# A change to a kernel

A Trainium2 kernel in raw Bass. Each change is traced through the code before it is run; then its result is given, and at the end why.

## The inputs

From the reference program:

~~~python
kernel_name = 'mk_gnn_ffn_d4_gnn_r8_38f386'
~~~

The reference program's inputs, by name, type and shape:

~~~text
x: float32 [6250, 256]
src: int32 [100000]
dst: int32 [100000]
edge_weight: float32 [100000]
L0_ffn_gate_w: float32 [256, 8]
L0_ffn_gate_b: float32 [8]
L0_ffn_w1: float32 [8, 256, 1024]
L0_ffn_b1: float32 [8, 1024]
L0_ffn_w2: float32 [8, 1024, 256]
L0_ffn_b2: float32 [8, 256]
L1_gnn_W: float32 [256, 256]
L1_gnn_a_left: float32 [8, 32]
L1_gnn_a_right: float32 [8, 32]
L1_ffn_weight: float32 [256, 256]
L1_ffn_bias: float32 [256]
L2_gnn_W: float32 [256, 256]
L2_gnn_b: float32 [256]
L2_gnn_bn_w: float32 [256]
L2_gnn_bn_b: float32 [256]
L2_ffn_gate_w: float32 [256, 8]
L2_ffn_gate_b: float32 [8]
L2_ffn_W1: float32 [8, 256, 512]
L2_ffn_b1: float32 [8, 512]
L2_ffn_W2: float32 [8, 512, 256]
L2_ffn_b2: float32 [8, 256]
L3_gnn_W_gcn: float32 [256, 64]
L3_gnn_b_gcn: float32 [64]
L3_gnn_g0: float32 [64]
L3_gnn_beta0: float32 [64]
L3_gnn_W1: float32 [64, 256]
L3_gnn_a_src1: float32 [4, 64]
L3_gnn_a_dst1: float32 [4, 64]
L3_gnn_b1: float32 [256]
L3_gnn_g1: float32 [256]
L3_gnn_beta1: float32 [256]
L3_gnn_W2: float32 [256, 256]
L3_gnn_a_src2: float32 [4, 64]
L3_gnn_a_dst2: float32 [4, 64]
L3_gnn_b2: float32 [256]
L3_gnn_g2: float32 [256]
L3_gnn_beta2: float32 [256]
L3_ffn_Wg: float32 [256, 8]
L3_ffn_bg: float32 [8]
L3_ffn_W1: float32 [8, 256, 512]
L3_ffn_b1: float32 [8, 512]
L3_ffn_W2: float32 [8, 512, 256]
L3_ffn_b2: float32 [8, 256]
~~~

## The kernel

This version passes the check below. Parts that the changes do not touch are left out, as marked.

~~~python
import numpy as np
import concourse.bass as bass
from concourse import mybir
from contextlib import ExitStack
F32 = mybir.dt.float32
BF16 = mybir.dt.bfloat16
I32 = mybir.dt.int32
ALU = mybir.AluOpType
ACT = mybir.ActivationFunctionType
AX = mybir.AxisListType
DVE, PE, ACTE = mybir.EngineType.DVE, mybir.EngineType.PE, mybir.EngineType.Activation
P = 128
# ... lines 13 to 15 left out
NP = NT * P
LAST = N_NODES - (NT - 1) * P
J = 14
CH = P * J
NC = -(-N_EDGES // CH)
EP = NC * CH
LC = N_EDGES - (NC - 1) * CH
LP, LR = divmod(LC, J)
# ... lines 24 to 26 left out
assert LR > 0 and NC <= P and NT % GROUP == 0
class Phase:
    def __init__(self, nc, name):
        self.nc, self.name, self.stack, self.sems = nc, f"{name}_{nc.next_id()}", ExitStack(), []
    def __enter__(self):
        return self
    def __exit__(self, *failed):
        self.stack.close()
        if failed[0] is None:
            self.nc.clear_and_free_semaphores(self.sems)
            self.nc.all_engine_barrier()
    def sb(self, name, shape, dt=F32):
        return self.stack.enter_context(self.nc.sbuf_tensor(f"{self.name}_{name}", shape, dt))
    def ps(self, name, shape, dt=F32):
        return self.stack.enter_context(self.nc.psum_tensor(f"{self.name}_{name}", shape, dt))
    def sem(self, name):
        self.sems.append(self.nc.alloc_semaphore(f"{self.name}_{name}"))
        return self.sems[-1]
class Chain:
    def __init__(self, eng, sem, base=0):
        self.eng, self.sem, self.base, self.n = eng, sem, base, 0
    def do(self, ins, wait=True):
        ins.then_inc(self.sem, 1)
        self.n += 1
        if wait:
            self.eng.wait_ge(self.sem, self.base + self.n)
def by_two(eng, n, body):
    with eng.Fori(0, n // 2) as i:
        body(2 * i, 0)
        body(2 * i + 1, 1)
    if n % 2:
        body(n - 1, 0)
def dram_view(ap, offset, dims):
    return bass.AP(tensor=ap.tensor, offset=offset, ap=[list(d) for d in dims])
def registers(nc, engine, values, most, waited):
    if waited:
        _, loaded = nc.values_load_multi_w_load_instructions(values, engines=(engine,), min_val=0, max_val=most)
    else:
# ... lines 65 to 70 stand in the diff
    with Phase(nc, "const") as ph:
        zeroed, placed, seq = ph.sem("zeroed"), ph.sem("placed"), ph.sem("seq")
        x_in, pad = ph.sem("x_in"), ph.sem("pad")
        iota_i = ph.sb("iota_i", [P, P], I32)
        with nc.Block() as block:
            @block.gpsimd
            def _(gp):
                nc.gpsimd.memset(g.slide[:, :], 0.0).then_inc(zeroed, 1)
                nc.gpsimd.memset(g.ones[:, :], 1.0).then_inc(placed, 1)
                gp.wait_ge(zeroed, 1)
                nc.gpsimd.affine_select(out=g.slide[:, :], in_=g.slide[:, :], compare_op=ALU.not_equal, fill=1.0,
                                        base=P, pattern=[[-1, 3 * P]], channel_multiplier=1).then_inc(placed, 1)
                nc.gpsimd.iota(iota_i[:, :], [[1, P]], base=0, channel_multiplier=0).then_inc(seq, 1)
            @block.vector
            def _(dv):
                nc.vector.memset(g.x[:, NT - 1, :], 0.0).then_inc(pad, 1)
                dv.wait_ge(seq, 1)
                nc.vector.tensor_copy(g.iota[:, :], iota_i[:, :]).then_inc(placed, 1)
            @block.sync
            def _(sp):
                sp.dma_start(g.x[:, 0:NT - 1, :], g.x_dram[0:(NT - 1) * P, :].rearrange("(t p) d -> p t d", p=P)).then_inc(x_in, 16)
                sp.wait_ge(pad, 1)
                sp.dma_start(g.x[0:LAST, NT - 1, :], g.x_dram[(NT - 1) * P:N_NODES, :]).then_inc(x_in, 16)
                sp.wait_ge(x_in, 32)
def edge_tables(nc, g):
    with Phase(nc, "edge") as ph:
        around = ph.sb("around", [P, NC, J + 2], I32)
        dst_i = ph.sb("dst_i", [P, NC * J], I32)
        hi_i = ph.sb("hi_i", [P, NC * J], I32)
        lo_i = ph.sb("lo_i", [P, NC * J], I32)
        hi = ph.sb("hi", [P, NC, J], BF16)
        lo = ph.sb("lo", [P, NC, J], BF16)
        iota_b = ph.sb("iota_b", [P, P], BF16)
        start = ph.sb("start", [P, NC, J])
        start_next = ph.sb("start_next", [P, NC, J])
        not_first = ph.sb("not_first", [P, NC, J])
        not_last = ph.sb("not_last", [P, NC, J])
# ... lines 108 to 135 left out
        with nc.Block() as block:
            @block.sync
            def _(sp):
# ... lines 139 to 146 left out
                sp.dma_start(g.src_idx[:, 0:full * J].rearrange("p (c j) -> p c j", j=J),
                             dram_view(src, 0, [[J, P], [CH, full], [1, J]])).then_inc(s_in, 16)
                sp.dma_start(g.src_idx[0:LP, full * J:NC * J], dram_view(src, e0, [[J, LP], [1, J]])).then_inc(s_in, 16)
                sp.dma_start(g.src_idx[LP:LP + 1, full * J:full * J + LR], dram_view(src, e0 + LP * J, [[J, 1], [1, LR]])).then_inc(s_in, 16)
# ... lines 151 to 155 left out
            def _(gp):
                nc.gpsimd.memset(g.src_idx[:, :], 0).then_inc(no_src, 1)
# ... lines 158 to 246 left out
                    nc.tensor.transpose(p_rs[:, a, :], resets[:, a, :], g.ident[:, :]).then_inc(rs_done, 1)
                pe.wait_ge(ops, 1)
                nc.tensor.matmul(p_deg[:, :], zero_b[:, 0:NT], zero_b[:, :], start=True, stop=False, skip_group_check=True)
                def count(c, s):
                    pe.wait_ge(hot, 2 * (c + 1))
                    for j in range(J):
                        last = nc.tensor.matmul(p_deg[:, :], hot_hi[:, s, j, :], hot_lo[:, s, j, :], start=False, stop=False, skip_group_check=True)
                    last.then_inc(hot_free, 1)
                by_two(pe, NC, count)
                nc.tensor.matmul(p_deg[:, :], zero_b[:, 0:NT], zero_b[:, :], start=False, stop=True, skip_group_check=True).then_inc(deg_done, 1)
                pe.wait_ge(deg_ready, 1)
                pe.wait_ge(tri_ready, 2)
                nc.tensor.matmul(p_off[:, :], tri[:, :], first[:, P - 1:P], start=True, stop=True).then_inc(off_done, 1)
                pe.wait_ge(deg_ready, 2)
                nc.tensor.transpose(p_t[:, 0, :], deg[:, :], g.ident[0:NT, 0:NT]).then_inc(t_done, 1)
                nc.tensor.transpose(p_t[:, 1, :], first[:, :], g.ident[0:NT, 0:NT]).then_inc(t_done, 1)
def setup(nc, a, out):
    g = Store()
    nc.keep = ExitStack()
    sb = lambda n, s, d=F32: nc.keep.enter_context(nc.sbuf_tensor(n, s, d))
    dr = lambda n, s, d=F32: nc.dram_tensor(n, s, d, kind="Internal").ap()
    g.a, g.out = a, out
    g.x_dram, g.src_dram, g.dst_dram = a["x"], a["src"], a["dst"]
    g.slide, g.ones, g.iota = sb("slide", [P, 3 * P]), sb("ones", [P, P]), sb("iota", [P, P])
    g.ident = g.slide[:, P:2 * P]
    g.x = sb("x", [P, NT, D])
    g.src_idx = sb("src_idx", [P, NC * J], I32)
    g.near = sb("near", [P, NC * J])
    g.fwd_reset, g.bwd_reset, g.fwd_block, g.bwd_block = (
        sb(n, [P, NC * J], BF16) for n in ("fwd_reset", "bwd_reset", "fwd_block", "bwd_block"))
    g.chunk_info, g.further_from = sb("chunk_info", [1, NC + 1, INFO], I32), sb("further_from", [1, NC], I32)
    g.deg, g.no_edges, g.first_edge = sb("deg", [P, NT]), sb("no_edges", [P, NT]), sb("first_edge", [P, NT], I32)
    g.rstd, g.shift = sb("rstd", [P, NT]), sb("shift", [P, NT])
    g.agg_wide = sb("agg", [P, NT + 1, D + 16])
    g.agg = g.agg_wide[:, 0:NT, :]
    g.table = dr("table", [NP, D + 8])
    g.inject8, g.inject4 = dr("inject8", [EP, 16]), dr("inject4", [EP, 8])
    g.resets_dram = dr("resets_dram", [NC, 2, P])
# ... lines 285 to 290 stand in the diff
        self.stats = ph.sb("n_stats", [P, NT, 6])
        self.mean, self.var, self.std, self.gap, self.eps = (ph.sb(n, [P, NT]) for n in ("n_mean", "n_var", "n_std", "n_gap", "n_eps"))
        self.measured, self.ops, self.rooted = ph.sem("n_measured"), ph.sem("n_ops"), ph.sem("n_rooted")
    def tile(self, i):
        one = bass.ds(i, 1)
        flat = lambda t: t.rearrange("p a d -> p (a d)")
        self.nc.vector.bn_stats(flat(self.stats[:, one, :]), flat(self.g.x[:, one, :])).then_inc(self.measured, 1)
    def vector(self, dv):
        V, g = self.nc.vector, self.g
        stats, mean, var, std, gap = (t[:, :] if len(t.shape) == 2 else t for t in (self.stats, self.mean, self.var, self.std, self.gap))
        ch = Chain(dv, self.ops)
        ch.do(V.memset(self.eps[:, :], LN_EPS))
        dv.wait_ge(self.measured, NT)
        ch.do(V.tensor_tensor(mean, stats[:, :, 1], stats[:, :, 4], ALU.add))
        ch.do(V.tensor_tensor(gap, stats[:, :, 1], stats[:, :, 4], ALU.subtract))
        ch.do(V.tensor_scalar(mean, mean, 0.5, None, ALU.mult))
        ch.do(V.tensor_tensor(var, stats[:, :, 2], stats[:, :, 5], ALU.add))
        ch.do(V.scalar_tensor_tensor(out=gap, in0=gap, scalar=0.25, in1=gap, op0=ALU.mult, op1=ALU.mult))
        ch.do(V.scalar_tensor_tensor(out=var, in0=var, scalar=1.0 / D, in1=gap, op0=ALU.mult, op1=ALU.add))
        dv.wait_ge(self.rooted, 1)
        ch.do(V.reciprocal(g.rstd[:, :], std))
        ch.do(V.scalar_tensor_tensor(out=g.shift[:, :], in0=mean, scalar=-1.0, in1=g.rstd[:, :], op0=ALU.mult, op1=ALU.mult))
    def scalar(self, ac):
        ac.wait_ge(self.ops, 7)
        self.nc.scalar.activation(self.std[:, :], self.var[:, :], ACT.Sqrt, bias=self.eps[:, 0:1]).then_inc(self.rooted, 1)
def layernorm_stats(nc, g):
    with Phase(nc, "ln") as ph:
        norms = Norms(nc, g, ph)
        with nc.Block() as block:
            @block.vector
            def _(dv):
                with dv.Fori(0, NT // GROUP) as i:
                    for u in range(GROUP):
                        norms.tile(GROUP * i + u)
                norms.vector(dv)
            @block.scalar
            def _(ac):
                norms.scalar(ac)
# ... lines 329 to 383 left out
def gat_table(nc, g, name, w, a_left, a_right, heads, din, out_in, table, inject, from_x):
    H, C, KB = heads, D // heads, -(-din // P)
    kp = min(din, P)
    cols = D + 3 * H
    with Phase(nc, name) as ph:
# ... lines 389 to 406 left out
        NG = NT // GROUP
# ... lines 408 to 414 left out
        rows = P if out_in else kp
        with nc.Block() as block:
            @block.sync
            def _(sp):
                sp.dma_start(w_in[0:rows, 0:OB, :], w.rearrange("(b p) n -> p b n", p=rows)).then_inc(loaded, 16)
# ... lines 420 to 422 left out
                def store(n, s):
                    sp.wait_ge(prod.taken, GROUP * n + GROUP + 2)
                    sp.dma_start(table[bass.ds(n * GROUP * P, GROUP * P), :].rearrange("(t p) d -> p t d", p=P), row[:, s, :, 0:D + H]).then_inc(stored[s], 16)
# ... lines 426 to 429 left out
            def _(gp):
                nc.gpsimd.iota(who[:, :, :], [[P, 2], [-C, H]], base=0, channel_multiplier=1).then_inc(seq, 1)
                def scatter(n, s):
# ... lines 433 to 436 left out
                    for u in range(GROUP):
                        gp.wait_ge(prod.taken, GROUP * n + u + 3)
                        gp.nop(nofuse=True)
                        gp.indirect_dma_start(inject, bass.IndirectOffsetOnAxis(idx[:, s, u:u + 1], 0), row[:, s, u, D + H:D + 3 * H], None,
# ... lines 441 to 484 left out
                prod.scalar(ac)
            @block.tensor
            def _(pe):
                pe.wait_ge(loaded, 5 * 16)
                for a in range(OB):
                    for b in range(2):
                        nc.tensor.transpose(p_w[:, 2 * a + b, 0:rows], w_in[0:rows, a, b * P:(b + 1) * P], g.ident[0:rows, 0:rows]).then_inc(wt, 1)
                pe.wait_ge(weights, 2)
                w_oi = w_in if out_in else w_tr
                for ib in range(KB):
                    for ob in range(2):
                        last = nc.tensor.matmul(p_a[0:kp, ib, :], w_oi[:, ob, ib * kp:(ib + 1) * kp], blockdiag[:, ob, :], start=(ob == 0), stop=(ob == 1))
                    last.then_inc(wa, 1)
                pe.wait_ge(weights, 3)
                prod.tensor(pe, rhs)
ATT = ("sides", "left", "forward", "carry_old", "carry", "blocked", "old", "merged", "backward", "carry_back", "blocked_back", "maximum",
       "z_left", "z_self", "z_maximum", "z_old", "fifth", "leaky", "leaky_max", "less", "less_old", "clamped")
HALF = J // 2
SPLIT = 3
def gather_pass(nc, g, name, table, width, heads=0, inject=None, begun=False):
    H = heads
    C = D // H if H else 0
    W = width + 2 * H
    HJ, Q = H * J, 2 * H
    n_att = len(ATT)
    step = {n: k + 1 for k, n in enumerate(ATT)}
    with Phase(nc, name) as ph:
        rows = ph.sb("rows", [P, R, J, W])
        hot = ph.sb("hot", [P, J, P])
        more_hot, more_near = ph.sb("more_hot", [P, 2, P]), ph.sb("more_near", [P, J])
        win = ph.sb("win", [P, W])
        moved = ph.sb("moved", [P, 2, 2 * P])
        base = ph.sb("base", [P, NT + 1])
        base_i = ph.sb("base_i", [P, NT + 1], I32)
        bank = lambda n: ph.ps(n, [P, 512])
        p_win = bank("p_win")
        p_out = [bank(f"p_out{k}") for k in range(2)]
        seq, setup_v, squared, halves, used, copied, placed, shifted, added = (
# ... lines 523 to 529 stand in the diff
            a, b, m = ph.sb("a", [P, Q, J]), ph.sb("b", [P, H, J]), ph.sb("m", [P, H, J])
            fifth, z_top = ph.sb("fifth", [P, 3 * HJ + H]), ph.sb("z_top", [P, HJ + H])
            e = fifth[:, 0:2 * HJ + H]
            old = ph.sb("old", [1, H])
            carry = ph.sb("carry", [Q, R, P + 1])
            back = ph.sb("back", [H, P + 1])
            resets_f, resets_b = ph.sb("resets_f", [P, Q, J]), ph.sb("resets_b", [P, H, J])
            fold, minus = ph.sb("fold", [1, H]), ph.sb("minus", [1, H])
            p_turn, p_f, p_w, p_v, p_z = (bank(n) for n in ("p_turn", "p_f", "p_w", "p_v", "p_z"))
            p_1, p_3, p_2, p_4 = p_turn[0:Q, 0:P], p_turn[0:H, P:2 * P], p_turn[:, 2 * P:2 * P + Q], p_turn[:, 2 * P + Q:2 * P + Q + H]
            flat_v, flat_a = p_v[:, 0:Q * J], p_v[:, Q * J:2 * Q * J]
            v, most = (t.rearrange("p (q j) -> p q j", q=Q) for t in (flat_v, flat_a))
            z = p_z[:, 0:3 * HJ + H]
            weight = p_w[:, 0:HJ].rearrange("p (j h) -> p j h", h=H)
            att, weighed, turned, exped, factor, scaled, spread = (
                ph.sem(n) for n in ("att", "weighed", "turned", "exped", "factor", "scaled", "spread"))
            side = [ph.sem(f"side{s}") for s in range(R)]
        def turns(eng, body):
            for c in range(R):
                body(c, c)
            with eng.Fori(1, NC // R - 1) as i:
                for s in range(R):
                    body(R * i + s, s)
            for c in range(NC - R, NC):
                body(c, c % R)
        assert NC % R == 0 and J % 2 == 0
        first_of = lambda c: isinstance(c, int) and c == 0
        last_of = lambda c: isinstance(c, int) and c == NC - 1
        def info(engine, c, k, n):
            return registers(nc, engine, g.chunk_info[0:1, bass.ds(c, 1), k:k + n].rearrange("p a k -> p (a k)"), NT - 1 if engine == DVE else P, waited=False)
        def earlier(engine, c):
            return registers(nc, engine, g.further_from[0:1, bass.ds(c, 1)], NT - 1, waited=True)[0]
        with nc.Block() as block:
            @block.sync
            def _(sp):
                def load(c, s):
                    sp.dma_start(inj[:, s, :, :], inject[bass.ds(c * CH, CH), :].rearrange("(p j) q -> p j q", j=J)).then_inc(side[s], 16)
                    sp.dma_start(reset[:, s, :, :].rearrange("q a p -> q (a p)"),
                                 g.resets_dram[bass.ds(c, 1), :, :].rearrange("c a p -> c (a p)").to_broadcast([Q, 2 * P])).then_inc(side[s], 16)
                if H:
                    for s in range(R):
                        load(s, s)
                    with sp.Fori(0, NC // R - 1) as i:
                        for s in range(R):
                            sp.wait_ge(used, 2 * (R * i + s) + 4)
                            load(R * i + R + s, s)
# ... lines 576 to 590 stand in the diff
                once = Chain(dv, setup_v)
                dv.wait_ge(seq, 1)
                once.do(V.tensor_copy(base[:, :], base_i[:, :]))
                once.do(V.memset(g.agg_wide[:, NT if begun else 0:, 0:W], 0.0))
                V.sem_inc(added, 2)
                V.sem_inc(more_added, 1)
                if H:
                    V.sem_inc(scaled, 2)
                    once.do(V.memset(p_z[:, :], 0.0))
                    once.do(V.memset(carry[:, R - 1, P:P + 1], -BIG))
                    once.do(V.memset(back[:, P:P + 1], -BIG))
                    once.do(V.memset(minus[:, :], -1.0))
                grid = lambda t, n: t.rearrange("p (q j) -> p q j", q=n)
                def attention(c, s):
                    n = Chain(dv, att, c * n_att)
                    def do(what, ins):
                        assert ATT[n.n] == what
                        n.do(ins)
                    edges = bass.ds(c * J, J)
                    over = lambda t, q: t[:, edges].unsqueeze(1).to_broadcast([P, q, J])
                    own = inj[:, s, :, H:Q].rearrange("p j h -> p h j")
                    left = rows[:, s, :, width:width + H].rearrange("p j h -> p h j")
# ... lines 613 to 619 stand in the diff
                        do("carry_old", V.tensor_copy(carry[:, s, 0:1], carry[:, (s - 1) % R, P:P + 1]))
                    def carried():
                        dv.wait_ge(turned, 4 * c + 1)
                        do("carry", V.tensor_tensor_scan(carry[:, s, 1:P + 1], reset[:, s, 0, :], p_1, carry[:, s, 0:1], ALU.add, ALU.max))
                    def backward():
                        dv.wait_ge(turned, 4 * c + 2)
                        do("blocked", V.tensor_tensor(v, over(g.fwd_block, Q), p_2.unsqueeze(2).to_broadcast([P, Q, J]), ALU.add))
                        do("old", V.tensor_copy(old[0:1, :], p_2[0:1, H:Q]))
                        do("merged", V.tensor_tensor(most, a[:, :, :], v, ALU.max))
                        do("backward", V.tensor_tensor_scan(b[:, :, :].rearrange("p q j -> p (q j)")[:, ::-1], resets_b[:, :, :].rearrange("p q j -> p (q j)")[:, ::-1],
                                                            flat_a[:, HJ:2 * HJ][:, ::-1], -BIG, ALU.add, ALU.max))
                    def carried_back():
                        dv.wait_ge(turned, 4 * c + 3)
                        do("carry_back", V.tensor_tensor_scan(back[:, 0:P][:, ::-1], reset[0:H, s, 1, ::-1], p_3[:, ::-1], -BIG, ALU.add, ALU.max))
                    def exponents():
                        dv.wait_ge(turned, 4 * c + 4)
                        do("blocked_back", V.tensor_tensor(v[:, 0:H, :], over(g.bwd_block, H), p_4.unsqueeze(2).to_broadcast([P, H, J]), ALU.add))
                        do("maximum", V.tensor_tensor(m[:, :, :], b[:, :, :], v[:, 0:H, :], ALU.max))
                        do("z_left", V.tensor_tensor(grid(z[:, 0:HJ], H), most[:, 0:H, :], left, ALU.add))
                        do("z_self", V.tensor_tensor(grid(z[:, HJ:2 * HJ], H), most[:, 0:H, :], own, ALU.add))
                        do("z_maximum", V.tensor_tensor(z[:, 2 * HJ:3 * HJ], flat_a[:, 0:HJ], m[:, :, :].rearrange("p q j -> p (q j)"), ALU.add))
                        do("z_old", V.tensor_tensor(z[0:1, 3 * HJ:], most[0:1, 0:H, 0], old[0:1, :], ALU.add))
                        if not first_of(c):
                            dv.wait_ge(exped, 3 * c)
                        do("fifth", V.tensor_scalar(fifth[:, :], z, 0.2, None, ALU.mult))
                        do("leaky", V.tensor_tensor(z[:, 0:2 * HJ], z[:, 0:2 * HJ], fifth[:, 0:2 * HJ], ALU.max))
                        do("leaky_max", V.tensor_tensor(z_top[:, :], z[:, 2 * HJ:], fifth[:, 2 * HJ:], ALU.max))
                        do("less", V.tensor_tensor(grid(e[:, 0:2 * HJ], 2), grid(z[:, 0:2 * HJ], 2), z_top[:, 0:HJ].unsqueeze(1).to_broadcast([P, 2, HJ]), ALU.subtract))
                        do("less_old", V.tensor_tensor(e[0:1, 2 * HJ:], z_top[0:1, HJ:], grid(z_top[0:1, 0:HJ], H)[:, :, 0], ALU.subtract))
                        do("clamped", V.tensor_scalar(e[0:1, 2 * HJ:], e[0:1, 2 * HJ:], 0.0, None, ALU.min))
                    return start, carried, backward, carried_back, exponents
                def weighted(c, s, half):
                    dv.wait_ge(exped, 3 * c + 3)
                    js = slice(half * HALF, (half + 1) * HALF)
                    x = rows[:, s, js, 0:width].rearrange("p j (h c) -> p j h c", h=H)
                    V.tensor_tensor(x, x, weight[:, js, :].unsqueeze(3).to_broadcast([P, HALF, H, C]), ALU.mult).then_inc(weighed, 1)
                def add(c, tile):
# ... lines 657 to 668 left out
                def further(c, tile, more):
                    dv.nop(nofuse=True)
                    with dv.If(0 < more):
                        before = earlier(DVE, c)
                        with dv.Fori(0, more) as r:
                            k = nc.s_assert_within(tile + 1 + r, 1, NT - 1, skip_runtime_bounds_check_because="the loop ends at the chunk's last tile")
# ... lines 675 to 689 left out
                def turn(c, s):
                    nxt = (s + 1) % R
# ... lines 692 to 722 left out
            def _(ac):
# ... lines 724 to 731 left out
                def place(c, s):
# ... lines 733 to 735 left out
                    at, = info(ACTE, c, 3, 1)
                    nc.scalar.activation(moved[:, s % 2, :], g.slide[:, bass.ds(at, 2 * P)], ACT.Identity).then_inc(placed, 1)
# ... lines 738 to 742 left out
                def exps(c, s):
# ... lines 744 to 749 left out
                    nc.scalar.activation(rows[:, s, :, width:W].rearrange("p j (b h) -> p b h j", b=2), by_edge, ACT.Exp).then_inc(exped, 1)
# ... lines 751 to 755 left out
                def turn(c, s):
                    hots(c, 1)
                    if not last_of(c):
# ... lines 759 to 762 left out
                        if H:
                            exps(c + 1, (s + 1) % R)
# ... lines 765 to 774 left out
            def _(pe):
# ... lines 776 to 791 left out
                def further(c, s, more):
                    pe.nop(nofuse=True)
                    with pe.If(0 < more):
                        if H:
                            pe.wait_ge(weighed, 2 * c + 2)
                        if not first_of(c):
                            pe.wait_ge(copied, c)
                            pe.wait_ge(added, 2 * c + 2)
                        before = earlier(PE, c)
                        with pe.Fori(0, more) as r:
                            q = before + r
                            pe.wait_ge(more_added, 2 * q + 1)
                            for part in range(HALF):
                                pe.wait_ge(more_parts, HALF * q + part + 1)
                                for u in range(2):
                                    j = 2 * part + u
                                    last = nc.tensor.matmul(p_win[:, 0:W], more_hot[:, u, :], rows[:, s, j, :], start=(j == 0), stop=(j == J - 1))
                                last.then_inc(more_used, 1)
                            pe.wait_ge(more_copied, q + 1)
                            shift(s).then_inc(more_shifted, 1)
                            pe.wait_ge(more_added, 2 * q + 3)
                def sums(c, s, j0, j1):
                    for j in range(j0, j1):
                        if j % HALF == 0:
                            pe.wait_ge(halves, 2 * c + j // HALF + 1)
                            if H:
                                pe.wait_ge(weighed, 2 * c + j // HALF + 1)
                        last = nc.tensor.matmul(p_win[:, 0:W], hot[:, j, :], rows[:, s, j, :], start=(j == 0), stop=(j == J - 1))
                        if j % HALF == HALF - 1:
                            last.then_inc(used, 1)
                def turn(c, s):
                    nxt = (s + 1) % R
                    pe.nop(nofuse=True)
                    more, = info(PE, c, 2, 1)
                    pe.wait_ge(placed, c + 1)
                    t = (lambda k: turn_of(c + 1, nxt, k)) if H and not last_of(c) else (lambda k: None)
                    if H:
                        pe.wait_ge(exped, 3 * c + 1)
                        pe.wait_ge(scaled, 2 * c + 2)
                        nc.tensor.matmul(p_f[:, 0:H], g.ones[0:1, :], g.ones[0:1, 0:H], start=True, stop=False)
# ... lines 832 to 838 stand in the diff
                    t(1)
                    further(c, s, more)
                    pe.nop(nofuse=True)
                    if not first_of(c):
                        pe.wait_ge(copied, c)
                    sums(c, s, 0, SPLIT)
                    t(2)
                    sums(c, s, SPLIT, HALF)
                    t(3)
                    sums(c, s, HALF, J)
                if H:
                    for k in range(4):
                        turn_of(0, 0, k)
                turns(pe, turn)
                shift_before(NC, NC)
def c_uses(c, s, n):
    return n * (c // R + 1) if isinstance(c, int) else n * ((c - s) // R + 1)
def gat_finish(nc, g, name, table, heads, eps):
    H, C = heads, D // heads
    with Phase(nc, name) as ph:
        own = ph.sb("own", [P, 2, GROUP, D])
        total, inv = ph.sb("total", [P, NT, H]), ph.sb("inv", [P, NT, H])
        seq = ph.sem("seq")
        prod, mixed, scaled = ph.sem("prod"), ph.sem("mixed"), ph.sem("scaled")
        loaded = [ph.sem(f"loaded{s}") for s in range(2)]
        with nc.Block() as block:
            @block.sync
            def _(sp):
                for n in range(NT // GROUP):
                    if n >= 2:
                        sp.wait_ge(mixed, n - 1)
                    sp.dma_start(own[:, n % 2, :, :], table[n * GROUP * P:(n + 1) * GROUP * P, 0:D].rearrange("(t p) d -> p t d", p=P)).then_inc(loaded[n % 2], 16)
            @block.vector
            def _(dv):
                ch = Chain(dv, seq)
                weights, selfs = g.agg[:, :, D:D + H], g.agg[:, :, D + H:D + 2 * H]
                ch.do(nc.vector.tensor_tensor(selfs, selfs, g.no_edges[:, :].unsqueeze(2).to_broadcast([P, NT, H]), ALU.add))
# ... lines 876 to 954 left out
def ln_rows(nc, g, name, table):
    with Phase(nc, name) as ph:
        made, stored = ph.sem("made"), ph.sem("stored")
        with nc.Block() as block:
# ... lines 959 to 963 left out
            def _(sp):
                for n in range(NT // GROUP):
                    sp.wait_ge(made, GROUP * (n + 1))
                    sp.dma_start(table[n * GROUP * P:(n + 1) * GROUP * P, :].rearrange("(t p) d -> p t d", p=P), g.agg[:, n * GROUP:(n + 1) * GROUP, 0:D]).then_inc(stored, 16)
# ... lines 968 to 970 left out
QW = QT * P
class TableWeights:
    def __init__(self, nc, g, ph, w, a_left, a_right, heads, KB, kp):
        self.nc, self.g, self.w, self.sides, self.H, self.KB, self.kp = nc, g, w, (a_left, a_right), heads, KB, kp
        H = heads
# ... lines 976 to 1010 left out
        V, H, kp = self.nc.vector, self.H, self.kp
# ... lines 1012 to 1026 left out
        V, H, kp = self.nc.vector, self.H, self.kp
# ... lines 1028 to 1030 left out
def turned_norm(nc, g, name, kind, bias, gamma, beta, elu=False, heads=0, own_table=None, w=None, table_of=None, table=None, inject=None):
    BN_EPS, NB = 1e-5, 3
# ... lines 1033 to 1035 left out
    H = heads
    C = D // H if H else 0
    into_x = table is None
    tiles = lambda q: range(q * QT, min(NT, (q + 1) * QT))
    span = lambda q: slice(q * QT, min(NT, (q + 1) * QT))
    width = lambda q: P * len(tiles(q))
    cols_of = lambda q: slice(q * QW, q * QW + width(q))
    valid = lambda q: slice(q * QW, min(N_NODES, q * QW + width(q)))
    real = lambda q: min(N_NODES - q * QW, width(q))
    tail = real(NQ - 1)
    assert tail % 2 == 0 and 0 < tail <= QW
    with Phase(nc, name) as ph:
# ... lines 1048 to 1065 left out
        if lin:
            w_in, wt, at = ph.sb("w_in", [P, 2, D]), ph.sb("wt", [P, 2, D]), ph.sb("at", [P, 2, 2, QW])
# ... lines 1068 to 1090 left out
        with nc.Block() as block:
            @block.sync
            def _(sp):
# ... lines 1094 to 1096 left out
                def own_rows(q):
# ... lines 1098 to 1100 left out
                    sp.dma_start(own[:, q % NB, 0:len(tiles(q)), :], own_table[at_row:at_row + width(q), 0:D].rearrange("(t p) d -> p t d", p=P)).then_inc(loaded[q % NB], 16)
# ... lines 1102 to 1114 left out
                if not into_x:
                    for q in range(NQ):
                        sp.wait_ge(taken, tiles(q)[-1] + 1)
                        sp.dma_start(table[q * QW:q * QW + width(q), :].rearrange("(t p) d -> p t d", p=P), row[:, q % NB, 0:len(tiles(q)), 0:D + H]).then_inc(stored[q % NB], 16)
# ... lines 1119 to 1121 left out
            def _(gp):
# ... lines 1123 to 1137 left out
                if not into_x:
                    for q in range(NQ):
                        for t in tiles(q):
                            gp.wait_ge(taken, t + 1)
                            gp.indirect_dma_start(inject, bass.IndirectOffsetOnAxis(g.first_edge[:, t:t + 1], 0), row[:, q % NB, t - q * QT, D + H:D + 3 * H], None,
# ... lines 1143 to 1146 left out
            def _(pe):
# ... lines 1148 to 1158 left out
                def multiply(q):
# ... lines 1160 to 1162 left out
                    for ob in range(2):
                        for k in range(2):
                            last = mm(p_o[q % 2][ob][:, 0:width(q)], wt[:, k, ob * P:(ob + 1) * P], at[:, q % 2, k, 0:width(q)], start=(k == 0), stop=(k == 1))
# ... lines 1166 to 1206 left out
            def _(ac):
# ... lines 1208 to 1210 left out
                for q in range(NQ):
# ... lines 1212 to 1214 left out
                    for b in range(FB):
                        if lin:
                            last = A.activation(at[:, q % 2, b, 0:width(q)], p_t[q % 2][b][:, 0:width(q)], ACT.Identity)
                        else:
                            last = A.activation(ht[0:kp, b, cols_of(q)], p_t[q % 2][b][0:kp, 0:width(q)], ACT.Relu if gcn else ACT.Identity, bias=vec[0:kp, 0, b:b + 1])
# ... lines 1220 to 1237 left out
            def _(dv):
# ... lines 1239 to 1255 left out
                for q in range(NQ):
# ... lines 1257 to 1266 left out
                    if lin:
                        dv.wait_ge(multiplied, q + 1)
                        for b in range(2):
                            last = V.tensor_scalar(ht[:, b, cols_of(q)], p_o[q % 2][b][:, 0:width(q)], vec[:, 0, b:b + 1], None, ALU.add)
# ... lines 1271 to 1390 left out
def l3_gnn(nc, g, p):
    gcn_table(nc, g, "gcn", p["W_gcn"])
    gather_pass(nc, g, "gcnp", g.table64, 64)
    turned_norm(nc, g, "n0", "gcn", p["b_gcn"], p["g0"], p["beta0"], heads=4, w=p["W1"], table_of=(p["a_src1"], p["a_dst1"]), table=g.table4, inject=g.inject4)
    gather_pass(nc, g, "g2", g.table4, D, 4, g.inject4)
    turned_norm(nc, g, "n1", "gat", p["b1"], p["g1"], p["beta1"], elu=True, heads=4, own_table=g.table4,
                w=p["W2"], table_of=(p["a_src2"], p["a_dst2"]), table=g.table4, inject=g.inject4)
# ... lines 1398 to 1402 left out
TILES = (2 * N_NODES + E * (P - 1)) // P
# ... lines 1404 to 1430 left out
def front(nc, g, name, w, bias, top2, softmax, prefetch, room_known=None):
    K, NG = 1 + top2, NT // GROUP
    NB = 5 if top2 else NG
    with Phase(nc, name) as ph:
# ... lines 1435 to 1457 left out
        at, ind, te, tr, rem = (spare[:, end - (k + 1) * TILES:end - k * TILES] for k in range(5))
# ... lines 1459 to 1474 left out
        with nc.Block() as block:
# ... lines 1476 to 1481 left out
            def _(gp):
# ... lines 1483 to 1493 left out
                for n in range(NG):
# ... lines 1495 to 1498 left out
                    for k in range(K):
                        gp.wait_ge(put_ready, K * n + k + 1)
                        for u in range(GROUP):
                            t = n * GROUP + u
                            gp.indirect_dma_start(g.expert_rows, bass.IndirectOffsetOnAxis(put[:, k, t:t + 1], 0), row[:, n % NB, u, 0:put_w], None,
# ... lines 1504 to 1507 left out
            def _(ac):
                def normalise(t):
                    n, u = divmod(t, GROUP)
# ... lines 1511 to 1528 left out
                for t in range(NT):
# ... lines 1530 to 1532 left out
                    n, u = divmod(t, GROUP)
# ... lines 1534 to 1544 left out
            def _(pe):
                mm = nc.tensor.matmul
                def turn(t):
                    n, u = divmod(t, GROUP)
# ... lines 1549 to 1554 left out
                def multiply(t):
                    n, u = divmod(t, GROUP)
# ... lines 1557 to 1572 left out
                for t in range(NT):
# ... lines 1574 to 1576 left out
                    n, u = divmod(t, GROUP)
# ... lines 1578 to 1582 left out
            def _(dv):
# ... lines 1584 to 1652 left out
                ch.do(V.tensor_copy(at, at_i[:, :]))
                if top2:
# ... lines 1655 to 1663 left out
                    ch.do(V.tensor_scalar(tr, at, float(P), None, ALU.mult))
                    ch.do(V.tensor_scalar(rem, at, -float(P), count[:, 0:1], ALU.mult, ALU.add))
                    for e in range(1, E):
                        ch.do(V.tensor_scalar(ind, at, bases[:, e - 1:e], None, ALU.is_ge))
# ... lines 1668 to 1680 left out
                else:
                    RT = ROOM // P
                    ch.do(V.tensor_scalar(count[:, :], count[:, :], float(CAP), None, ALU.min))
                    ch.do(V.tensor_scalar(te[:, 0:RT], at[:, 0:RT], float(P), who[:, 0:1], ALU.mult, ALU.add))
# ... lines 1685 to 1699 left out
def clear_rest(eng, g, zero, sem, e):
    def write(r, rows, q, parts):
        part = rows // P * RW // parts
        assert part <= ZERO and part * parts == rows // P * RW
        region = g.expert_rows[bass.ds(r * REGION + ROOM, rows), :].rearrange("(p r) w -> p (r w)", p=P)
# ... lines 1705 to 1712 left out
class RoomWeights:
    def __init__(self, nc, own, w1, b1, w2, b2):
# ... lines 1715 to 1720 left out
        self.w_in = [nc.alloc_semaphore(f"e0_w_in{s}") for s in range(2)]
# ... lines 1722 to 1732 left out
class TileWeights:
    def __init__(self, nc, g, own, w1, b1, w2, b2):
# ... lines 1735 to 1744 left out
        self.w_in = nc.alloc_semaphore(f"{name}_w_in")
# ... lines 1746 to 1754 left out
def experts_by_room(nc, g, name, wt):
# ... lines 1756 to 1760 left out
    with Phase(nc, name) as ph:
# ... lines 1762 to 1790 left out
        with nc.Block() as block:
            @block.sync
            def _(sp):
                def rows(e):
                    sp.dma_start(xin[:, :, :], g.expert_rows[bass.ds(e * REGION, ROOM), :].rearrange("(t p) d -> p t d", p=P)).then_inc(x_in, 16)
                rows(0)
                def expert(e, s):
                    if not final(e):
# ... lines 1799 to 1802 left out
                        rows(e + 1)
# ... lines 1804 to 1848 left out
            def _(gp):
# ... lines 1850 to 1864 left out
                def expert(e, s):
# ... lines 1866 to 1871 left out
                    for t in range(RT):
                        gp.wait_ge(made, RT * e + t + 1)
                        gp.nop(nofuse=True)
                        gp.indirect_dma_start(g.back, bass.IndirectOffsetOnAxis(idx[:, s, t:t + 1], 0), y[:, t % NY, :], None,
# ... lines 1876 to 1954 left out
def experts_by_tile(nc, g, name, wt):
    F, HB = wt.F, wt.HB
    w1s, b1s, w2s, w_in = wt.w1s, wt.b1s, wt.w2s, wt.w_in
    with Phase(nc, name) as ph:
# ... lines 1959 to 1980 left out
        with nc.Block() as block:
            @block.sync
            def _(sp):
# ... lines 1984 to 1987 left out
                def load(i, s, at):
# ... lines 1989 to 1993 left out
                    sp.dma_start(xin[:, s, :], g.expert_rows[bass.ds(starts[at], P), :]).then_inc(x_in[s], 16)
# ... lines 1995 to 1997 left out
            def _(gp):
                def scatter(i, s, at):
# ... lines 2000 to 2002 left out
                    gp.indirect_dma_start(g.back, bass.IndirectOffsetOnAxis(idx[:, s:s + 1], 0), y[:, s, :], None,
# ... lines 2004 to 2008 left out
            def _(pe):
# ... lines 2010 to 2012 left out
                def turn(i, s, at):
# ... lines 2014 to 2018 left out
                def first(i, s, at):
                    pe.wait_ge(copied, i + 3)
                    pe.wait_ge(biased, i + 1)
                    for k in range(2):
                        last = nc.tensor.matmul(p_h[s % 2][:, :], xt[:, s % 2, k, :], w1s[:, of(at), k * F:(k + 1) * F].rearrange("p a f -> p (a f)"), start=(k == 0), stop=(k == 1))
                    last.then_inc(up, 1)
                def turn_hidden(i, s, at):
# ... lines 2026 to 2030 left out
                def second(i, s, at):
                    pe.wait_ge(h_copied, i + 3)
                    pe.wait_ge(made, i + 1)
                    for b in range(HB):
                        last = nc.tensor.matmul(p_y[s % 2][:, :], ht[:, s % 2, b, :], w2s[:, of(at), b * D:(b + 1) * D].rearrange("p a f -> p (a f)"), start=(b == 0), stop=(b == HB - 1))
# ... lines 2036 to 2039 left out
            def _(ac):
                nc.scalar.sem_inc(copied, 2)
                nc.scalar.sem_inc(curved, 2)
                def copy(i, s, at):
# ... lines 2044 to 2046 left out
                def curve(i, s, at):
# ... lines 2048 to 2052 left out
            def _(dv):
# ... lines 2054 to 2058 left out
                def bias(i, s, at):
                    dv.wait_ge(up, i + 3)
                    dv.wait_ge(curved, i + 1)
                    nc.vector.tensor_tensor(hb[:, s % 2, :], p_h[s % 2][:, :], b1s[:, of(at), :].rearrange("p a f -> p (a f)"), ALU.add).then_inc(biased, 1)
                def out(i, s, at):
# ... lines 2064 to 2066 left out
                    nc.vector.tensor_tensor(y[:, s, :], p_y[s % 2][:, :], b2s[:, of(at), :].rearrange("p a f -> p (a f)"), ALU.add).then_inc(made, 1)
                def copy_hidden(i, s, at):
# ... lines 2069 to 2071 left out
                def number(i, s, at):
# ... lines 2073 to 2082 left out
def combine(nc, g, name, weights, measured=False, out=None):
    K, NG, NB = len(weights), NT // GROUP, 3
    with Phase(nc, name) as ph:
# ... lines 2086 to 2088 left out
        got = [ph.sem(f"got{s}") for s in range(NB)]
        plain = weights[0] is None
        per = K * (1 if plain else GROUP)
        with nc.Block() as block:
            @block.sync
            def _(sp):
                for n in range(NG):
                    if n >= NB:
                        sp.wait_ge(used, per * (n - NB + 1))
                    for k in range(K):
                        at = k * NP + n * GROUP * P
                        sp.dma_start(row[:, n % NB, k, :, :], g.back[at:at + GROUP * P, :].rearrange("(t p) d -> p t d", p=P)).then_inc(got[n % NB], 16)
            @block.scalar
            def _(ac):
                if measured:
                    norms.scalar(ac)
                if out is not None:
                    for n in range(NG):
                        ac.wait_ge(used, per * (n + 1))
                        at, full = n * GROUP * P, GROUP if n < NG - 1 else GROUP - 1
                        ac.dma_start(out[at:at + full * P, :].rearrange("(t p) d -> p t d", p=P), g.x[:, n * GROUP:n * GROUP + full, :]).then_inc(stored, 16)
# ... lines 2110 to 2112 left out
            def _(dv):
                V = nc.vector
                done = 0
                for n in range(NG):
                    dv.wait_ge(got[n % NB], 16 * K * (n // NB + 1))
# ... lines 2118 to 2170 left out
LU = 56
# ... lines 2172 to 2180 left out
def rotations(nc, g):
    with Phase(nc, "rot") as ph:
# ... lines 2183 to 2191 left out
        back_i, back = g.src_idx, ph.sb("back", [P, TP])
        keys, key8, edge = ph.sb("keys", [P, NUNIT * LU]), ph.sb("key8", [P, 8]), ph.sb("edge", [P, NUNIT * LU], I32)
        ids, got = ph.sb("ids", [P, LU], I32), ph.sb("got", [P, LU, 4])
# ... lines 2195 to 2202 left out
        (e_w, e_turns, e_src, e_dst, e_sin, e_half, e_cos, e_in, e_early, e_event, e_plain, e_reset, e_incl, e_is, e_d1, e_pc, e_psn,
         e_alpha, e_beta, e_c, e_s, e_tmp, e_read, e_self) = (small("e_" + n) for n in (
             "w", "turns", "src", "dst", "sin", "half", "cos", "in", "early", "event", "plain", "reset", "incl", "is", "d1", "pc", "psn",
             "alpha", "beta", "c", "s", "tmp", "read", "self"))
# ... lines 2207 to 2212 left out
        before, after = ph.sb("before", [P, P]), ph.sb("after", [P, P])
# ... lines 2214 to 2246 left out
        PER_E, PER_S = 56, 28
# ... lines 2248 to 2251 left out
        with nc.Block() as block:
# ... lines 2253 to 2279 left out
            def _(gp):
# ... lines 2281 to 2296 left out
                with gp.Fori(0, n) as q:
                    gp.wait_ge(to_ready, q + 1)
                    gp.nop(nofuse=True)
                    for k in range(TB):
                        gp.indirect_dma_start(g.steps, bass.IndirectOffsetOnAxis(e_to[:, k:k + 1], 0), e_rec[:, k, :], None,
# ... lines 2302 to 2308 left out
                with gp.Fori(0, n) as i:
# ... lines 2310 to 2314 left out
                    for k in range(LU):
                        gp.indirect_dma_start(got[:, k, :], None, g.late_records, bass.IndirectOffsetOnAxis(ids[:, k:k + 1], 0)).then_inc(fetched, 16)
# ... lines 2317 to 2319 left out
            def _(dv):
# ... lines 2321 to 2523 left out
                with dv.Fori(0, units) as i:
                    dv.wait_ge(fetched, 16 * LU * (i + 1))
                    s = Chain(dv, ao, 4 * LU * i)
                    for k in range(LU):
                        one, other = f[k % 2], oh[k % 2]
                        s.do(V.tensor_scalar(one[:, :], iota[:, :], got[:, k, 2:3], got[:, k, 0:1], ALU.is_equal, ALU.mult), wait=False)
                        s.do(V.tensor_scalar(other[:, :], iota[:, :], got[:, k, 2:3], got[:, k, 1:2], ALU.is_equal, ALU.mult))
# ... lines 2531 to 2587 left out
            def _(pe):
# ... lines 2589 to 2607 left out
                with pe.Fori(0, n) as b:
                    at = PER_S * b
                    pe.wait_ge(so, at + COEFS)
# ... lines 2611 to 2615 left out
                    for k in range(LEVELS):
# ... lines 2617 to 2621 left out
                        pe.wait_ge(so, at + (T_MADE if k == 0 else LEVEL + k))
                        mm(p_t[:, 0:D], now[:, 1, :], t[:, :], start=True, stop=True).then_inc(applied, 1)
                    pe.wait_ge(so, at + LEVEL + LEVELS)
# ... lines 2625 to 2663 left out
def gnn_ffn_stack(nc, a, out):
# ... lines 2665 to 2671 left out
    gat_table(nc, g, "t1", a["L1_gnn_W"], a["L1_gnn_a_left"], a["L1_gnn_a_right"], 8, D, True, g.table, g.inject8, True)
    gather_pass(nc, g, "g1", g.table, D, 8, g.inject8)
    gat_finish(nc, g, "f1", g.table, 8, 1e-16)
# ... lines 2675 to 2698 left out
~~~

## The check

Each version is built for the chip and then run in the instruction-level simulator with its race detector on. The run must end, and the outputs must be finite and agree with the reference within bounds. A version can fail by a data race, a semaphore race, a deadlock, NaN or inf, wrong values, a read of memory that it has not written, or a refusal by the build. The simulator fills memory that was never written with NaN and refuses most reads of bytes that still belong to an earlier tile.

## Change 1, to the kernel above

~~~diff
--- before.py
+++ after.py
@@ -65,6 +65,8 @@
         _, loaded = nc.values_load_multi_w_load_instructions(values, engines=(engine,), min_val=0, max_val=most,
                                                              skip_runtime_bounds_check_because="the program has made them itself, in this range")
     return loaded
+def landing(i):
+    return 16 * (i // (UNDER_WAY + 1) + 1)
 class Store:
     pass
 def constants(nc, g):
@@ -285,6 +287,7 @@
     g.filled = nc.alloc_semaphore("filled")
     return g
 R = 4
+UNDER_WAY = 3
 class Norms:
     def __init__(self, nc, g, ph):
         self.nc, self.g = nc, g
@@ -523,7 +526,8 @@
             ph.sem(n) for n in ("seq", "setup_v", "squared", "halves", "used", "copied", "placed", "shifted", "added"))
         more_near_ready, more_parts, more_used, more_copied, more_shifted, more_added = (
             ph.sem(n) for n in ("more_near_ready", "more_parts", "more_used", "more_copied", "more_shifted", "more_added"))
-        got = [ph.sem(f"got{s}") for s in range(R)]
+        got = [ph.sem(f"got{s}") for s in range(UNDER_WAY + 1)]
+        landed = ph.sem("landed")
         if H:
             inj = ph.sb("inj", [P, R, J, Q])
             reset = ph.sb("reset", [Q, R, 2, P])
@@ -576,15 +580,22 @@
             @block.gpsimd
             def _(gp):
                 nc.gpsimd.iota(base_i[:, :], [[P, NT + 1]], base=0, channel_multiplier=0).then_inc(seq, 1)
+                def until_landed(read):
+                    gp.wait_ge(got[read % len(got)], landing(read))
                 for c in range(NC):
                     s = c % R
                     if c >= R:
                         gp.wait_ge(used, 2 * (c - R) + 4)
                     for j in range(J):
                         at = c * J + j
-                        gp.indirect_dma_start(rows[:, s, j, 0:width + H], None, table, bass.IndirectOffsetOnAxis(g.src_idx[:, at:at + 1], 0)).then_inc(got[s], 16)
-                    if H:
-                        gp.wait_ge(got[s], 16 * J * (c // R + 1))
+                        if at >= UNDER_WAY:
+                            until_landed(at - UNDER_WAY)
+                            if (at - UNDER_WAY) % J == J - 1:
+                                gp.sem_inc(landed, 1)
+                        gp.indirect_dma_start(rows[:, s, j, 0:width + H], None, table, bass.IndirectOffsetOnAxis(g.src_idx[:, at:at + 1], 0)).then_inc(got[at % len(got)], 16)
+                for read in range(NC * J - UNDER_WAY, NC * J):
+                    until_landed(read)
+                gp.sem_inc(landed, 1)
             @block.vector
             def _(dv):
                 V = nc.vector
@@ -613,7 +624,7 @@
                     def start():
                         dv.wait_ge(side[s], c_uses(c, s, 32))
                         do("sides", V.tensor_copy(v, inj[:, s, :, :].rearrange("p j q -> p q j")))
-                        dv.wait_ge(got[s], c_uses(c, s, 16 * J))
+                        dv.wait_ge(landed, c + 1)
                         do("left", V.tensor_tensor(v[:, H:Q, :], left, v[:, H:Q, :], ALU.max))
                         dv.wait_ge(spread, 2 * c + 2)
                         do("forward", V.tensor_tensor_scan(a[:, :, :].rearrange("p q j -> p (q j)"), resets_f[:, :, :].rearrange("p q j -> p (q j)"), flat_v, -BIG, ALU.add, ALU.max))
@@ -832,7 +843,7 @@
                         nc.tensor.matmul(p_f[:, 0:H], moved[0:1, s % 2, 0:P], minus[0:1, :], start=False, stop=False)
                         nc.tensor.matmul(p_f[:, 0:H], moved[0:1, s % 2, 0:P], fold[0:1, :], start=False, stop=True).then_inc(factor, 1)
                     else:
-                        pe.wait_ge(got[s], c_uses(c, s, 16 * J))
+                        pe.wait_ge(landed, c + 1)
                     t(0)
                     if not first_of(c):
                         shift_before(c, s)
~~~

### Trace

1. The hunks in order.
   - `landing(i)`: a module function, `16 * (i // (UNDER_WAY + 1) + 1)`.
   - `UNDER_WAY = 3`: a module constant beside `R = 4`.
   - `got`: now `UNDER_WAY + 1 = 4` semaphores, and one new semaphore, `landed`.
   - The gpsimd block: each read into `rows[:, s, j, ...]` increments `got[at % 4]` instead of `got[s]`; each read waits for the one three earlier; `landed` is raised once per chunk; the `if H` wait on `got[s]` goes; a tail loop is added.
   - Vector `start()`: waits `landed >= c + 1`.
   - PE without heads: waits `landed >= c + 1`.

2. Names. `landing` reads `UNDER_WAY` only when called, while the kernel is being traced, after the module has loaded. `until_landed` closes over `got` and `gp`. `sem_inc` is called elsewhere as `V.sem_inc(added, 2)` and `nc.scalar.sem_inc(copied, 2)`, and `gp` already takes `wait_ge`, `nop` and `indirect_dma_start`. The loop over `c` is a Python `range`, so every `at` and wait value is a plain number. No buffer grows, and one semaphore is added to a phase that frees its own at exit.

3. Can a wait on `got` be met by a different read? Reads 0, 1 and 2 issue with no wait, on semaphores 0, 1, 2.
   - At 3: wait `got[0] >= 16` (read 0), then issue on `got[3]`.
   - At 4: wait `got[1] >= 16`, then issue on `got[0]`. Read 0 was already awaited at 3.
   - At 5: wait `got[2] >= 16`, then issue on `got[1]`, awaited at 4.
   - At 30: wait for read 27 on `got[3]`, value 16 * (6 + 1) = 112. Reads on `got[3]` are 3, 7, 11, 15, 19, 23, 27, which is seven, so 112. Read 30 goes on `got[2]`; its predecessor 26 was awaited at 29.

   In general read `at - 4`, the previous user of that semaphore, is awaited at step `at - 1`. At most one DMA is in flight per semaphore when a further one issues. The Trainium skill's DMA page warns that two in-flight DMAs sharing a semaphore can satisfy a wait early; the rotation over four slots meets its advice of one semaphore per in-flight slot. Each wait is for the full multiple of 16.

4. Does `landed` count chunks correctly? The increment sits behind `(at - 3) % 14 == 13`. For chunk 0 that is `at = 16`, after the wait for read 13. Reads 0 to 12 were awaited at 3 to 15, so all fourteen have landed. Chunk 1 counts at `at = 30`, read 27. For the last chunk, the loop's final `at` is `14 * NC - 1`, whose wait is for `14 * NC - 4`, remainder 10, so no increment there. The tail awaits `14*NC - 3`, `-2`, `-1` and increments once. The total is `NC`, reached one at a time in chunk order. Only the gpsimd queue raises it, so `landed >= c + 1` has one meaning.

5. Is a sequencer increment sound as a completion signal here? The PSUM page of the Trainium skill says that an increment on a trailing nop does not signal that an engine instruction has finished. That applies to work merely dispatched. Here the sequencer first stands at `gp.wait_ge(got[read % len(got)], landing(read))`, which passes only after the DMA's own completion increments. The wait precedes `sem_inc` in that stream, so the consumer inherits the order. The warning does not bite.

6. Could the late increment make a cycle with slot reuse? Before chunk `c >= 4` gpsimd stops at `used >= 2 * (c - R) + 4`, with the last three reads of chunk `c - 1` not yet awaited.
   - At `c = 4` it needs `used >= 4`. `landed` was raised at `at = 16, 30, 44`, all below 56, so it stands at 3: chunks 0, 1 and 2.
   - `sums` raises `used` by two per chunk. Any priming is in an omitted line. Without priming, 4 demands chunks 0 and 1 summed; with two primed, chunk 0 only.
   - With heads, `turn(1)` interleaves `turn_of(2, ...)`, whose attention starts after `landed >= 3`. That value is available.
   - At general `c`, `landed` is `c - 1`. The harder reading needs chunk `c - 3` summed and attention of chunk `c - 2` begun, which waits for `landed >= c - 1`. It is met exactly.
   - Without heads, chunk `c - 3` needs only `landed >= c - 2`.

   No cycle forms. At the end nothing blocks the tail except DMA completion.

7. Which consumers read `rows`, and do they still have order? `left` in `start()` follows `dv.wait_ge(landed, c + 1)`. The weighting and `sums` with heads follow `exped` and `weighed`, which descend from that attention chain; ACT's write into the `width:W` columns comes through the same chain. Without heads PE takes the `landed` wait before `further` and `sums`. With symbolic `c` the target `c + 1` is the same kind of expression as `placed, c + 1` beside it. Any use of `got` in omitted lines cannot be checked; every printed one is converted.

8. What went with the removed `if H` wait? It held gpsimd until a chunk had fully landed before the next began. Overwriting slot `s` is guarded separately by `used`, still ahead of the first read of chunk `c`. Other slots are disjoint along the `R` dimension of `rows`. Phase exit stays safe because the tail awaits every outstanding read, now also without heads.

9. Two waits now stand in a row at a chunk's start (`used`, then `got`) before an indirect DMA. Both are static, and successive waits before one instruction are ordinary in this kernel, as in PE's `exped` then `scaled`. The offsets `g.src_idx[:, at:at + 1]` are unchanged.

10. The riskiest new access is the Vector read of `left` after an indirect signal; `until_landed(at - UNDER_WAY)` ahead of `gp.sem_inc(landed, 1)` closes it. The tightest progress point is step 6, which meets its requirement exactly. The forecast is a pass, with residual doubt in omitted lines.

Verdict before the run: it passes the check (chance of passing: 88 in 100).

### Result

The version passed the check. It also gave the right result on a Trainium2 chip.

## Why change 1 passed

A near version failed with a semaphore race:

~~~text
SemaphoreRace: Pool (I-7655) waits for semaphore $115 g1_7538_got0 >= 16, which can be met by Pool (I-7646) (incremented it to 16) and also by Pool (I-7652) (incremented it to 48): on hardware the wait may pass after either.
~~~

From that version to this one:

~~~diff
--- before.py
+++ after.py
@@ -66,4 +66,6 @@
                                                              skip_runtime_bounds_check_because="the program has made them itself, in this range")
     return loaded
+def landing(i):
+    return 16 * (i // (UNDER_WAY + 1) + 1)
 class Store:
     pass
@@ -525,5 +527,6 @@
         more_near_ready, more_parts, more_used, more_copied, more_shifted, more_added = (
             ph.sem(n) for n in ("more_near_ready", "more_parts", "more_used", "more_copied", "more_shifted", "more_added"))
-        got = [ph.sem(f"got{s}") for s in range(R)]
+        got = [ph.sem(f"got{s}") for s in range(UNDER_WAY + 1)]
+        landed = ph.sem("landed")
         if H:
             inj = ph.sb("inj", [P, R, J, Q])
@@ -577,8 +580,7 @@
             @block.gpsimd
             def _(gp):
-                def landed(read):
-                    chunk, j = divmod(read, J)
-                    return 16 * (J * (chunk // R) + j + 1)
                 nc.gpsimd.iota(base_i[:, :], [[P, NT + 1]], base=0, channel_multiplier=0).then_inc(seq, 1)
+                def until_landed(read):
+                    gp.wait_ge(got[read % len(got)], landing(read))
                 for c in range(NC):
                     s = c % R
@@ -588,6 +590,11 @@
                         at = c * J + j
                         if at >= UNDER_WAY:
-                            gp.wait_ge(got[(at - UNDER_WAY) // J % R], landed(at - UNDER_WAY))
-                        gp.indirect_dma_start(rows[:, s, j, 0:width + H], None, table, bass.IndirectOffsetOnAxis(g.src_idx[:, at:at + 1], 0)).then_inc(got[s], 16)
+                            until_landed(at - UNDER_WAY)
+                            if (at - UNDER_WAY) % J == J - 1:
+                                gp.sem_inc(landed, 1)
+                        gp.indirect_dma_start(rows[:, s, j, 0:width + H], None, table, bass.IndirectOffsetOnAxis(g.src_idx[:, at:at + 1], 0)).then_inc(got[at % len(got)], 16)
+                for read in range(NC * J - UNDER_WAY, NC * J):
+                    until_landed(read)
+                gp.sem_inc(landed, 1)
             @block.vector
             def _(dv):
@@ -618,5 +625,5 @@
                         dv.wait_ge(side[s], c_uses(c, s, 32))
                         do("sides", V.tensor_copy(v, inj[:, s, :, :].rearrange("p j q -> p q j")))
-                        dv.wait_ge(got[s], c_uses(c, s, 16 * J))
+                        dv.wait_ge(landed, c + 1)
                         do("left", V.tensor_tensor(v[:, H:Q, :], left, v[:, H:Q, :], ALU.max))
                         dv.wait_ge(spread, 2 * c + 2)
@@ -837,5 +844,5 @@
                         nc.tensor.matmul(p_f[:, 0:H], moved[0:1, s % 2, 0:P], fold[0:1, :], start=False, stop=True).then_inc(factor, 1)
                     else:
-                        pe.wait_ge(got[s], c_uses(c, s, 16 * J))
+                        pe.wait_ge(landed, c + 1)
                     t(0)
                     if not first_of(c):
~~~

The riskiest place is a wait for one read while later reads are in flight. Before read 3 is issued, `until_landed(0)` waits `got[0] >= 16` while reads 1 and 2 are under way. They increment `got[1]` and `got[2]`, so only read 0 can meet it. `.then_inc(got[at % len(got)], 16)` keeps this true: read `at - 4`, the previous user of that semaphore, was awaited one trip earlier.

The near version put all 14 reads of a chunk on `got[s]` yet waited for single reads: reads 0, 1 and 2 all raised `got0`, then the queue waited for `>= 16`. The message shows one increment reaching 16 and another reaching 48; these are likely reads 0 and 2.

The rule comes from the message, and the DMA skill page agrees: two DMAs in flight on one semaphore can satisfy a wait for one of them early, so a read awaited singly must not share its semaphore with another read that the wait does not count and that is ordered neither after the wait nor after the increments it counts.

The kernel before the change also shared `got[s]` among 14 reads, but every printed wait there was for a whole chunk, `16 * J * (c // R + 1)`, with `used` ahead of the slot's reuse. Rotation removes a per-chunk total, so `landed` replaces it, raised only after the chunk's last read is awaited. The simulator and the chip both passed this version.

The trace in hindsight. Step 3 decided it, naming the rotation and the skill page's rule of one semaphore per in-flight slot, which is the very fault in the near version's message. Recounted: read 27 is the seventh on `got[3]`, giving 112; chunk 0 counts at `at = 16`, chunk 1 at 30; the last in-loop wait leaves remainder 10; `landed` totals `NC`. Step 6 rested partly on left-out lines for any priming of `used` and the Vector `turn`, and step 7 on unseen uses of `got`; the pass settles that no deadlock or missing order was met there in these runs.

To carry over. When a change adds waits for individual DMAs while others stay in flight, check that every increment of the awaited semaphore that the wait does not count is ordered after the wait or after the increments it counts, and that whatever per-chunk total this removes is replaced by a signal raised after the chunk's last read is awaited.
